# A change to a kernel

A Trainium2 kernel in raw Bass. Each change is traced through the code before it is run; then its result is given, and at the end why.

## The inputs

From the reference program:

~~~python
kernel_name = 'mk_vit_tower_d2_tok_img1024_r4_e45bf7'
~~~

The reference program's inputs, by name, type and shape:

~~~text
x: float32 [32, 3, 96, 96]
L0_tok_W_lin: float32 [256, 768]
L0_tok_b_lin: float32 [256]
L0_tok_class_token: float32 [1, 1, 256]
L0_tok_position_embeddings: float32 [1, 37, 256]
L0_attn_wq: float32 [16, 64, 256]
L0_attn_wk: float32 [16, 64, 256]
L0_attn_wv: float32 [16, 64, 256]
L0_attn_wo: float32 [256, 1024]
L0_ffn_w1: float32 [256, 1024]
L0_ffn_b1: float32 [1024]
L0_ffn_w2: float32 [1024, 256]
L0_ffn_b2: float32 [256]
L1_attn_Wq: float32 [256, 1024]
L1_attn_Wk: float32 [256, 1024]
L1_attn_Wv: float32 [256, 1024]
L1_attn_Wo: float32 [1024, 256]
L1_attn_bo: float32 [256]
L1_ffn_gate_weight: float32 [8, 256]
L1_ffn_w1: float32 [8, 1024, 256]
L1_ffn_b1: float32 [8, 1024]
L1_ffn_w2: float32 [8, 256, 1024]
L1_ffn_b2: float32 [8, 256]
~~~

## The kernel

This version passes the check below. Parts that the changes do not touch are left out, as marked.

~~~python
from contextlib import ExitStack
import concourse.bass as bass
from concourse import mybir
F32 = mybir.dt.float32
F32R = mybir.dt.float32r
BF16 = mybir.dt.bfloat16
I32 = mybir.dt.int32
ALU = mybir.AluOpType
ACT = mybir.ActivationFunctionType
AX_X = mybir.AxisListType.X
P = 128
B, C, IMG, PATCH = 32, 3, 96, 16
SIDE = IMG // PATCH
TOK = SIDE * SIDE + 1
D = 256
KD = D // P
KF = C * PATCH * PATCH // P
HEADS, DH = 16, 64
HD = HEADS * DH
KO = HD // P
FF = 1024
KH = FF // P
E = 8
TOPK = 4 * 256 * 6
NLOG = B * TOK * E
GI = 3
GW = GI * TOK + 1
MASK_ROWS = TOK + GI
NG = -(-B // GI)
NTOK = [min(GI, B - g * GI) * TOK for g in range(NG)]
T = (NG - 1) * GW + NTOK[-1]
GC = 3
CW = GC * GW
NC = -(-NG // GC)
CHUNKS = [(c * CW, min(CW, T - c * CW)) for c in range(NC)]
GROWS = DH + E
TC = B * TOK
MW = 2 * -(-TC // (2 * NC))
MCHUNKS = [(c * MW, min(MW, TC - c * MW)) for c in range(NC)]
TM = GI * TOK
GROUPS = [list(range(c * GC, min((c + 1) * GC, NG))) for c in range(NC)]
PACKED = [(GROUPS[c][0] * TM, sum(NTOK[g] for g in GROUPS[c])) for c in range(NC)]
RCUT = [a // 2 * 2 for a, w in PACKED] + [TC]
RCHUNKS = [(RCUT[c], RCUT[c + 1] - RCUT[c]) for c in range(NC)]
TURNED = [[g for g in range(NG) if RCUT[c] < g * TM + NTOK[g] <= RCUT[c + 1]] for c in range(NC)]
QH = 4
UNITS = [(c, half, g) for c in range(NC) for half in range(2) for g in GROUPS[c]]
NUNIT = len(UNITS)
LAST = [max(u for u in range(NUNIT) if UNITS[u][0] == c) for c in range(NC)]
LN_ORDER = [(0, 0)] + [(i + n, j) for i in (0, 2) for c in range(NC) for n, j in ((0, c + 1), (1, c - 1))
                       if 0 <= j < NC] + [(1, NC - 1), (2, 0), (3, NC - 1)]
LN_ORDER.sort(key=lambda nc: (nc[0] // 2, 2 * (nc[1] - 1) + 4 * (nc[0] % 2) + nc[0] % 2))
LN_WHOLE = ((0, 0), (1, NC - 1), (2, 0), (3, NC - 1))
EPS = 1e-5
UNIT = 256.0
MAGIC = 1.5 * 2.0 ** 23
KNOT = 64.0
MAGIC_F = MAGIC / KNOT
MAGIC_Y = MAGIC / UNIT
MAGIC_F_BITS = 0x48400000
KNOT_BITS = int(KNOT) - 1
BL = 32
BIG = 3.4028234663852886e38
S_POS = 0
S_CLS = S_POS + KD * TOK
S_BLIN = S_CLS + KD
S_BO = S_BLIN + KD
# ... lines 68 to 71 left out
S_GATE = S_B2M + KD * E
S_END = S_GATE + KD * E
SPLITS = 4
NP = KH * NC // 2
PIECE = KD * 1024
WSLOTS = 4
def vit_tower(nc, x, w_lin, weights, small, ident_in, mask_in, b1_in, out):
    with ExitStack() as ctx:
        def sb(name, shape, dt=F32):
            return ctx.enter_context(nc.sbuf_tensor(name, shape, dt))
        def sem(name):
            return ctx.enter_context(nc.semaphore(name))
# ... lines 84 to 125 left out
        bank = {n: ctx.enter_context(nc.psum_tensor(n, [P, 512], F32))
                for n in ("D0", "D1", "S0", "S1", "T0", "T1", "O0", "O1")}
        BD = [bank["D0"], bank["D1"]]
        BS = [bank["S0"], bank["S1"]]
        BT = [bank["T0"], bank["T1"]]
        BO = [bank["O0"], bank["O1"]]
        BH = BD + BS
        BF = BS + BD
        BJ = BD + [BO[1]]
        BLN = BT[1]
# ... lines 136 to 210 left out
        gt_ready = sem("gt_ready")
        gb_mm = sem("gb_mm")
        gb_act = sem("gb_act")
        m1_mm = sem("m1_mm")
        m_gelu = sem("m_gelu")
        m_high = sem("m_high")
        m_hid = sem("m_hid")
        m2_mm = sem("m2_mm")
        m_y = sem("m_y")
        h_moe = sem("h_moe")
        stored = sem("stored")
        FIRST_W = 1 + NC
        NSTART = FIRST_W + 2
        LATE_W = FIRST_W + 4
        NPIECE = FIRST_W + len(weights)
        W2_FF = FIRST_W + 5
        V_ATTN0 = FIRST_W + 2
        RING = [0, 1] + [i for i in range(FIRST_W, NPIECE) if i not in (V_ATTN0, W2_FF)]
        def past(i):
            return 1 if i > W2_FF else 0
        def ring(i):
            return RING.index(i)
        def piece_split(i):
            if i == FIRST_W + 9:
                return (pool_split, 3)
            if i >= LATE_W:
                return (dve_split, i - LATE_W + 1 - past(i) - (i > FIRST_W + 9))
            return (start_split, i + 1) if i < NSTART else (pool_split, i - NSTART + 1)
        def slot(j):
            return (j if j < 6 else j + 3) % WSLOTS
        def piece_place(i):
            if i == 0:
                return [wslot[:, WSLOTS - 1, k, 0:KF * D] for k in range(2)]
            if i < FIRST_W:
                c = i - 1
                return [hid[:, c % 2, k, 0:KF * CHUNKS[c][1]] for k in range(2)]
            return [wslot[:, slot(i - FIRST_W), k, :] for k in range(2)]
        def piece_raw(i):
            if 2 <= i <= 3:
                n = KF * CW
                return work[:, :, :].rearrange("p m n -> p (m n)")[:, (i - 2) * n:(i - 2) * n + piece_size(i)]
            if i == 4:
                return vbuf[:, :, :].rearrange("p s n -> p (s n)")[:, 0:piece_size(i)]
            if i == V_ATTN0:
                return w2f[:, :]
            return raw[:, ring(i) % 2, 0:piece_size(i)]
        def landed(eng, i):
            if i == V_ATTN0:
                eng.wait_ge(v0_in, 16)
            elif 2 <= i <= 4:
                eng.wait_ge(patch_in[i - 2], 16)
            else:
                k = ring(i)
                eng.wait_ge(raw_in[k % 2], 16 * (k // 2 + 1))
        def w_half(t, k):
            n = KF * D // 2
            return t[:, k * n:(k + 1) * n]
        def x0_half(t, k):
            n = KF * CHUNKS[0][1] // 2
            return t[:, k * n:(k + 1) * n]
        def x1_half(t, k):
            n = KF * CHUNKS[1][1] // 2
            return t[:, k * n:(k + 1) * n]
        def piece_size(i):
            return KF * D if i == 0 else KF * CHUNKS[i - 1][1] if i < FIRST_W else PIECE
        def place_free(i):
            if i < FIRST_W:
                return (emb_mm, KD * (i - 2)) if i >= 3 else None
            j = i - FIRST_W
            if j < WSLOTS - 1:
                return None
            return [(emb_mm, KD * NC),
                    (qk_mm[0], 16 * NC - 4), None, (qk_mm[0], 16 * NC), (v_mm[0], NUNIT), (out_mm[0], KD * NC),
                    (ff1_mm, KH * NC), (qk_mm[1], 16 * NC - 4), (qk_mm[1], 16 * NC), (v_mm[1], NUNIT),
                    (out_mm[1], KD * NC),
                    ][j - 3] if j < 14 else ((m1_mm, m2_mm)[j % 2], (KH, KD)[j % 2] * NC * ((j - 14) // 2 + 1))
        W_QKVO = [0, 6]
        W_FF, W_MOE = 4, 10
        def weight(j, k, width):
            return wslot[:, slot(j), k, :].rearrange("p (a n) -> p a n", n=width)
        def wait_weight(eng, j):
            eng.wait_ge(*piece_split(FIRST_W + j))
        def v_half(u):
            return vbuf[:, u // 2 % 2, u % 2 * 512:(u % 2 + 1) * 512]
        def cols(g):
            return slice(g * GW, g * GW + NTOK[g])
        def packed(g):
            return slice(g * TM, g * TM + NTOK[g])
        def span(n, c):
            return PACKED[c] if n == 3 else CHUNKS[c]
        def ff_bufs(p):
            w = CHUNKS[2 * p // KH][1]
            def pair(t, k):
                return t[:, 2 * k * CW:2 * (k + 1) * CW].rearrange("p (i n) -> p i n", i=2)
            if p % 3 == 0:
                three = [ffs[:, 2 * k:2 * k + 2, :] for k in range(3)]
            elif p % 3 == 1:
                three = ([pair(probs[:, :, :].rearrange("p s n -> p (s n)"), k) for k in range(2)]
                         + [pair(probsT[:, :, :].rearrange("p s n -> p (s n)"), 0)])
            else:
                flat = vbuf[:, :, :].rearrange("p s n -> p (s n)")
                three = [pair(flat, k) for k in range(3)]
            return [t[:, :, 0:w] for t in three]
        def ff_rows(p):
            c, m = 2 * p // KH, 2 * p % KH
            return work[:, KH * (c % 2) + m:KH * (c % 2) + m + 2, 0:CHUNKS[c][1]]
        def moe_add(pool, e, c, dc):
            a, w = MCHUNKS[c]
            j = (e * NC + c) * KD + dc
            pool.wait_ge(m_y, j + 1)
            if j >= KD * NC:
                pool.wait_ge(h_moe, j - KD * NC + 1)
            nc.gpsimd.tensor_tensor(h[:, dc, a:a + w], h[:, dc, a:a + w], moe_y(j)[:, 0:w],
                                    ALU.add).then_inc(h_moe, 1)
        def moe_first(pool, j):
            c, dc = j // KD, j % KD
            a, w = MCHUNKS[c]
            pool.wait_ge(gb_act, PLACE[0, c] + 1)
            pool.wait_ge(m_y, j + 1)
            y = moe_y0(j)[:, 0:w]
            nc.gpsimd.tensor_tensor(y, y, moe_gate(0, c)[:, 0:w], ALU.mult).then_inc(y0_gated, 1)
            pool.wait_ge(y0_gated, j + 1)
            nc.gpsimd.tensor_tensor(h[:, dc, a:a + w], h[:, dc, a:a + w], y, ALU.add).then_inc(h_moe, 1)
        SPREAD = [(e, c) for e in [1, 0] + list(range(2, E)) for c in range(NC)]
        PLACE = {ec: i for i, ec in enumerate(SPREAD)}
        def spread_at(e, c, m):
            if e == 1 and c == 2:
                return m
            return PLACE[e, m // 2] if e >= 2 and c == 1 and m % 2 else None
        def moe_y0(j):
            return vbuf[:, j // 3, j % 3 * CW:(j % 3 + 1) * CW] if j < 6 else probs[:, j - 6, 0:CW]
        def moe_hid(s, k):
            j, m, w = s // KH, s % KH, MCHUNKS[s // KH % NC][1]
            return hid[:, j % 2, k, m * CW:m * CW + w]
        def moe_g(s):
            return work[:, s % 4, :]
        def moe_y(j):
            return work[:, 4 + j % 4, :]
        def moe_gate(e, c):
            return work[:, 8 + (e % 2) * NC + c, :]
        def heads_out(k, c, half, a, nt):
            m = QH * half
            return hid[:, c % 2, k, :].rearrange("p (m n) -> p m n", n=CW)[:, m:m + QH, a:a + nt]
        def out_pair(nt):
            return BO[0][:, 0:QH * GW].rearrange("p (m n) -> p m n", n=GW)[:, :, 0:nt]
        def halves(n, c):
            return sum((n, k) not in LN_WHOLE for k in range(c + 1))
        def before(n, c):
            i = LN_ORDER.index((n, c))
            return LN_ORDER[i - 1] if i else None
        def tail_weight(l):
            return (FIRST_W + W_FF, FIRST_W + 6) if l == 0 else (FIRST_W + W_MOE, FIRST_W + W_MOE + 1)
        def place_in_half(u):
            c, half, g = UNITS[u]
            return GROUPS[c].index(g), len(GROUPS[c])
        def qk_blocks(u):
            if u >= NUNIT:
                return []
            c, half, g = UNITS[u]
            if half == 1 and c + 1 == NC:
                return []
            p, n = place_in_half(u)
            first = 16 * c + 8 * (half + 1)
            return list(range(first + 8 * p // n, first + 8 * (p + 1) // n))
        def values_last(u):
            p, n = place_in_half(u) if u < NUNIT else (0, 0)
            return p == n - 1 and len(qk_blocks(u)) > 0 and out_due(u) is None
        def blocks_first(u):
            if out_due(u) is not None:
                return 0
            return len(qk_blocks(u)) if values_last(u) else 1
        def out_due(u):
            return LAST.index(u - 2) if u - 2 in LAST else None
        def ln_unit(p):
            return p if out_due(p - 1) is not None else p - 1
        def ln_due(l, u):
            for p in (u, u + 1):
                if not 0 <= p < NUNIT or u >= NUNIT or place_in_half(p)[0] > 0 or ln_unit(p) != u:
                    continue
                c, half, g = UNITS[p]
                n, chunk = 2 * l + half, c - 1 if half else c + 1
                if 0 <= chunk < NC:
                    return (n, chunk)
            return None
        def job_names():
            names = [("qk", i) for i in range(8)]
            for u in range(NUNIT + 2):
                if u < NUNIT:
                    names.append(("v", u))
                blocks = [("qk", i) for i in qk_blocks(u)]
                if out_due(u) is not None:
                    blocks = [("out", KD * out_due(u) + dc) for dc in range(KD)] + blocks
                names += blocks
            return {name: i for i, name in enumerate(names)}, names
        JOB, JOBS = job_names()
        def job_bank(kind, i):
            return BJ[JOB[kind, i] % 3]
        def out_bank(l, i):
            return BT[0] if (l, i) == (0, KD * NC - 1) else job_bank("out", i)
        def job_bank_free(l, kind, i):
            j = JOB[kind, i] - 3
            if j < 0:
                if l == 0:
                    return (h_set, KD * (NC - 1) + j + 4) if j + 3 < KD else None
                return (ff_t, KH * NC + j + 2) if j + 3 < KD else (ff2_ev, KD * NC)
            old, k = JOBS[j]
            return ({"qk": qk_act, "v": v_dve, "out": h_attn}[old][l], k + 1)
        def qk_row(i):
            half, k = i // 8 % 2, i % 8
            return KO * (k // QH) + QH * half + k % QH
        block = ctx.enter_context(nc.Block())
        @block.sync
        def _(sp):
            for i in range(NPIECE):
                if i == V_ATTN0:
                    sp.dma_start(w2f[:, :], weights[i - FIRST_W]).then_inc(v0_in, 16)
                    continue
                if i == W2_FF:
                    sp.wait_ge(*piece_split(V_ATTN0))
                    sp.dma_start(w2f[:, :], weights[i - FIRST_W]).then_inc(w2_in, 16)
                    continue
                if i >= FIRST_W:
                    sp.wait_ge(*piece_split(RING[ring(i) - 2]))
                if i == 0:
                    src = w_lin
                elif i < FIRST_W:
                    a, w = CHUNKS[i - 1]
                    src = x[:, :, a:a + w]
                else:
                    src = weights[i - FIRST_W]
                dst = piece_raw(i)
                if i == 0:
                    n, w0 = KF // 2, CHUNKS[0][1]
                    sp.dma_start(w_half(dst, 0), w_half(src, 0)).then_inc(w_in, 16)
                    sp.dma_start(x0_half(piece_raw(1), 0).rearrange("p (k n) -> p k n", k=n),
                                 x[:, 0:n, 0:w0]).then_inc(x0_in, 16)
                    dst, src = w_half(dst, 1), w_half(src, 1)
                if i == 2:
                    n = KF // 2
                    sp.dma_start(x1_half(dst, 0).rearrange("p (k n) -> p k n", k=n),
                                 src[:, 0:n, :]).then_inc(x1_in, 16)
                    dst, src = x1_half(dst, 1).rearrange("p (k n) -> p k n", k=n), src[:, n:KF, :]
                elif i == 1:
                    n = KF // 2
                    dst, src = x0_half(dst, 1).rearrange("p (k n) -> p k n", k=n), src[:, n:KF, :]
                elif 0 < i < FIRST_W:
                    dst = dst.rearrange("p (k n) -> p k n", k=KF)
                sp.dma_start(dst, src).then_inc(patch_in[i - 2] if 2 <= i <= 4 else raw_in[ring(i) % 2], 16)
                if i == 1:
                    sp.dma_start(prm[:, :], small).then_inc(small_in, 16)
                if i == 2:
                    sp.dma_start(ident[:, :], ident_in).then_inc(mats_in, 16)
                    sp.dma_start(maska[:, :, :], mask_in).then_inc(mats_in, 16)
                    sp.dma_start(b1row[0:1, :], b1_in).then_inc(mats_in, 16)
                    sp.dma_start(b1row[BL:BL + 1, :], b1_in).then_inc(mats_in, 16)
            for c, (a, w) in enumerate(MCHUNKS):
                sp.wait_ge(h_moe, KD * NC * (E - 1) + KD * (c + 1))
                sp.dma_start(out[:, :, a:a + w], h[:, :, a:a + w]).then_inc(stored, 16)
            sp.wait_ge(stored, 16 * NC)
        @block.gpsimd
        def _(pool):
            nc.gpsimd.memset(mean_w[:, :], 1.0 / D).then_inc(consts, 1)
            nc.gpsimd.memset(c_eps[:, :], EPS).then_inc(consts, 1)
            nc.gpsimd.memset(one_r[:, :].bitcast(F32), 1.0).then_inc(consts, 1)
            nc.gpsimd.memset(b1r[:, :].bitcast(F32), 0.0).then_inc(consts, 1)
            nc.gpsimd.memset(c_magic[:, :], MAGIC).then_inc(consts, 1)
            nc.gpsimd.memset(c_knot0[:, :], -MAGIC / UNIT).then_inc(consts, 1)
            nc.gpsimd.memset(c_knot1[:, :], (KNOT - MAGIC) / UNIT).then_inc(consts, 1)
            def split(i):
                pool.wait_ge(high_ready, i + 1 - past(i))
                if i == V_ATTN0:
                    pool.wait_ge(*piece_split(i - 1))
                high, low = piece_place(i)
                nc.gpsimd.tensor_tensor(low, piece_raw(i), high.bitcast(F32), ALU.subtract).then_inc(pool_split, 1)
            def out_quarter(l, k):
                i = FIRST_W + W_QKVO[l] + 3
                pool.wait_ge(high_ready, i + 1 - past(i))
                if k == 0 and l == 0:
                    pool.wait_ge(*piece_split(FIRST_W + 2))
                high, low = piece_place(i)
                sl = slice(k * PIECE // SPLITS, (k + 1) * PIECE // SPLITS)
                nc.gpsimd.tensor_tensor(low[:, sl], piece_raw(i)[:, sl], high.bitcast(F32)[:, sl],
                                        ALU.subtract).then_inc(pool_split if k == SPLITS - 1 else pool_part, 1)
            def normalise(l):
                for q in range(2 * NUNIT):
                    nt, k = NTOK[UNITS[q // 2][2]], QH * (q % 4)
                    pr = probs[0:nt, q % 4, :].rearrange("p (h n) -> p h n", h=QH)[:, :, 0:nt]
                    rb = rsum[0:nt, k:k + QH].rearrange("p (h n) -> p h n", n=1).to_broadcast([nt, QH, nt])
                    pool.wait_ge(s_inv[l], q + 1)
                    nc.gpsimd.tensor_tensor(pr, pr, rb, ALU.mult).then_inc(p_norm[l], 1)
                    if q % 2 and q // 2 < SPLITS:
                        out_quarter(l, q // 2)
            split(V_ATTN0)
            normalise(0)
            normalise(1)
            for e in range(1, E):
                for c in range(NC):
                    if e == 1 and c == 0:
                        for j in range(KD * NC):
                            moe_first(pool, j)
                    for dc in range(KD):
                        moe_add(pool, e, c, dc)
        def split_products(pe, psum, w, xs, n, last_sem, between=None, first=True):
            k = 0
            for i in range(n):
                (wh, wl), (xh, xl) = w(i), xs(i)
                for a, b in ((wh, xh), (wh, xl), (wl, xh)):
                    mm = pe.matmul(psum, a, b, start=(first and k == 0), stop=(k == 3 * n - 1))
                    k += 1
                if between is not None and i == n // 2 - 1:
                    between()
            mm.then_inc(last_sem, 1)
        @block.tensor
        def _(pe):
            def hidden(slot, kk, a, w):
                return [hid[:, slot, k, kk * CW + a:kk * CW + a + w] for k in range(2)]
            def normed(kk, sl):
                return [xn[:, k, kk, sl] for k in range(2)]
            def embed_part(c, dc, ks, first, last):
                a, w = CHUNKS[c]
                wl = [wslot[:, WSLOTS - 1, k, 0:KF * D].rearrange("p (a n) -> p a n", n=D) for k in range(2)]
                for i in ks:
                    (wh, ww) = [t[:, i, dc * P:(dc + 1) * P] for t in wl]
                    (xh, xl) = [hid[:, c % 2, k, i * w:(i + 1) * w] for k in range(2)]
                    for a, b in ((wh, xh), (wh, xl), (ww, xh)):
                        mm = pe.matmul(BD[dc][:, 0:w], a, b, start=first, stop=(last and i == KF - 1 and a is ww))
                        first = False
                if last:
                    mm.then_inc(emb_mm, 1)
            def embed(c, dc):
                if dc == 0:
                    pe.wait_ge(*piece_split(1 + c))
                pe.wait_ge(h_set, KD * (c - 1) + dc + 1)
                embed_part(c, dc, range(KF), True, True)
            NORMED = [h_set, h_attn[0], h_ff, h_attn[1]]
# ... lines 546 to 572 left out
            ROUTER_BANK = [BO[0], BT[0], BS[1], BO[1]]
            def router(c):
                a, w = RCHUNKS[c]
                if c == 0:
                    pe.wait_ge(params, 6)
                pe.wait_ge(ln_out[3], c + 1)
                split_products(pe, ROUTER_BANK[c][0:GROWS, 0:w],
                               lambda i: [gateR[:, k, i, :] for k in range(2)],
                               lambda i: normed(i, slice(a, a + w)), KD, lt_mm)
            def turn_logits(c):
                pe.wait_ge(lt_out, max(c, 1) + 1)
                for g in TURNED[c]:
                    mm = pe.transpose(BT[0][0:NTOK[g], g * E:(g + 1) * E], logT[0:E, packed(g)], ident[0:E, 0:E])
                mm.then_inc(log_mm, 1)
# ... lines 587 to 618 left out
            def attention(l, n):
                q_w, k_w, v_w, o_w = (W_QKVO[l] + i for i in range(4))
                def take_bank(kind, i):
                    if job_bank_free(l, kind, i):
                        pe.wait_ge(*job_bank_free(l, kind, i))
                def keep_busy(kind, i, n):
                    take_bank(kind, i)
                    for _ in range(n):
                        pe.matmul(job_bank(kind, i)[:, 0:P], mean_w[:, :], mean_w[:, :], start=True, stop=True)
# ... lines 628 to 640 left out
                def project_v(u):
                    c, half, g = UNITS[u]
                    if u == 0:
                        wait_weight(pe, v_w)
                    take_bank("v", u)
                    split_products(pe, job_bank("v", u)[0:NTOK[g], :],
                                   lambda i: normed(i, cols(g)),
                                   lambda i: [weight(v_w, k, HD)[:, i, half * 512:(half + 1) * 512]
                                              for k in range(2)], KD, v_mm[l])
                def scores(u):
                    c, half, g = UNITS[u]
                    nt, a = NTOK[g], g * GW - CHUNKS[c][0]
                    if u == 0:
                        pe.wait_ge(mats_in, 64)
                    if place_in_half(u)[0] == 0:
                        pe.wait_ge(qk_act[l], 16 * c + 8 * (half + 1))
                    if u >= 1:
# ... lines 658 to 666 left out
                def transposes(q):
                    nt = NTOK[UNITS[q // 2][2]]
                    pe.wait_ge(p_norm[l], q + 1)
                    if q >= 1:
                        pe.wait_ge(t_dve[l], q)
                    for i in range(QH):
                        mm = pe.transpose(BT[0][0:nt, i * GW:i * GW + nt],
                                          probs[0:nt, q % 4, i * GW:i * GW + nt], ident[0:nt, 0:nt])
                    mm.then_inc(t_mm[l], 1)
# ... lines 676 to 706 left out
                for u in range(NUNIT + 2):
                    blocks, due = qk_blocks(u), out_due(u)
                    if u < NUNIT:
                        scores(u)
# ... lines 711 to 730 left out
                    elif u == NUNIT and l == 0:
                        ff_up1(1)
                    elif u > 0 and due is None and not blocks:
                        keep_busy(*ahead, 4)
                    if due is not None:
                        project_out(due, 0)
                    else:
# ... lines 738 to 743 left out
                    if l == 0 and u == NUNIT + 1:
                        ff_up1(4)
                        ff_up1(5)
                    if due is not None:
                        project_out(due, 1)
                    if l == 1 and u == NUNIT + 1:
# ... lines 750 to 799 left out
            def sum_counts(i):
                pe.wait_ge(cnt_ready, i + 1)
                pe.matmul(BT[1][:, 0:1], mean_w[:, :], count[:, i % 2:i % 2 + 1], start=True,
                          stop=True).then_inc(cnt_mm, 1)
            def moe_up(e, c):
# ... lines 805 to 809 left out
                for m in range(KH):
# ... lines 811 to 826 left out
                    if s == 6:
                        turn_logits(3)
                    if spread_at(e, c, m) is not None:
                        spread_gate(spread_at(e, c, m))
                    n = e * NC + c
# ... lines 832 to 837 left out
            def spread_gate(i):
                e, c = SPREAD[i]
                a, w = MCHUNKS[c]
                if i == 0:
                    pe.wait_ge(gt_ready, 1)
                    pe.wait_ge(gt_pick, 2)
                if i >= 2:
                    pe.wait_ge(gb_act, i - 1)
                pe.matmul(BT[i % 2][:, 0:w], pick[:, e:e + 1].to_broadcast([P, P]), gateT[:, a:a + w],
                          start=True, stop=True).then_inc(gb_mm, 1)
# ... lines 848 to 870 left out
        def _(act):
            def high_part(i):
                landed(act, i)
                if place_free(i):
                    act.wait_ge(*place_free(i))
                nc.scalar.activation(piece_place(i)[0], piece_raw(i), ACT.Copy).then_inc(high_ready, 1)
# ... lines 877 to 892 left out
            def square(n, c):
                w = span(n, c)[1]
                act.wait_ge(ln_xc[n], c + 1)
                if before(n, c):
                    n0, c0 = before(n, c)
                    act.wait_ge(ln_var[n0], c0 + 1)
                nc.scalar.activation(sq[:, :, 0:w], xc[:, :, 0:w], ACT.Square).then_inc(ln_sq[n], 1)
            def inv_root(n, c):
                w = span(n, c)[1]
                act.wait_ge(ln_var[n], c + 1)
                if before(n, c):
                    n0, c0 = before(n, c)
                    act.wait_ge(ln_out[n0], c0 + 1)
                nc.scalar.activation(rt[:, 0:w], BLN[:, 0:w], ACT.Ln,
                                     bias=c_eps[:, 0:1]).then_inc(ln_ln[n], 1)
                act.wait_ge(ln_ln[n], c + 1)
                nc.scalar.activation(rs[:, 0:w], rt[:, 0:w], ACT.Exp, scale=-0.5).then_inc(ln_rs[n], 1)
            def attention(l):
                def move_q(i):
                    w, row = CHUNKS[i // 16][1], qk_row(i)
                    act.wait_ge(qk_mm[l], i + 1)
                    nc.scalar.activation(work[:, row, 0:w], job_bank("qk", i)[:, 0:w], ACT.Copy,
                                         scale=DH ** -0.5 if row < KO else 1.0).then_inc(qk_act[l], 1)
                def exps(q):
                    nt = NTOK[UNITS[q // 2][2]]
                    for i in range(QH):
                        k = QH * (q % 4) + i
                        act.wait_ge(s_max[l], QH * q + i + 1)
                        nc.scalar.activation(probs[0:nt, q % 4, i * GW:i * GW + nt],
                                             probs[0:nt, q % 4, i * GW:i * GW + nt], ACT.Exp,
                                             bias=negmax[0:nt, k:k + 1], scale=-1.0,
                                             accum_out=sums[0:nt, k:k + 1]).then_inc(s_exp[l], 1)
                def high_out(u):
                    c, half, g = UNITS[u]
                    nt, a = NTOK[g], g * GW - CHUNKS[c][0]
                    act.wait_ge(o_mm[l], u + 1)
                    if c >= 2:
                        act.wait_ge(out_mm[l], KD * (c - 1))
                    nc.scalar.activation(heads_out(0, c, half, a, nt), out_pair(nt),
                                         ACT.Copy).then_inc(o_high[l], 1)
# ... lines 933 to 936 left out
                for u in range(NUNIT + 1):
                    blocks, due = qk_blocks(u), out_due(u)
                    if ln_due(l, u - 2):
                        inv_root(*ln_due(l, u - 2))
# ... lines 941 to 964 left out
            def ff_load(s):
                v = ff_bufs(s // 2)[0][:, s % 2, :]
                act.wait_ge(ff1_mm, s + 1)
                if s // 2 >= 3:
                    act.wait_ge(ff_q, s // 2 - 2)
                nc.scalar.activation(v, BF[s % 4][:, 0:CHUNKS[s // KH][1]], ACT.Identity,
                                     bias=c_magic[:, 0:1], scale=UNIT).then_inc(ff_t, 1)
            def ff_knots(p):
                v, y1, y0 = ff_bufs(p)
                act.wait_ge(ff_knot, p + 1)
                if p >= 3:
                    act.wait_ge(ff_hid, 2 * (p - 2))
                nc.scalar.activation(y0, y1, ACT.Gelu, bias=c_knot0[:, 0:1], scale=1.0 / UNIT).then_inc(ff_y0, 1)
                act.wait_ge(ff_y0, p + 1)
                nc.scalar.activation(y1, y1, ACT.Gelu, bias=c_knot1[:, 0:1], scale=1.0 / UNIT).then_inc(ff_y1, 1)
# ... lines 980 to 1000 left out
            def spread(i):
                e, c = SPREAD[i]
                w = MCHUNKS[c][1]
                act.wait_ge(gb_mm, i + 1)
                if e >= 2:
                    act.wait_ge(m_y, KD * ((e - 2) * NC + c + 1))
                nc.scalar.activation(moe_gate(e, c)[:, 0:w], BT[i % 2][:, 0:w], ACT.Copy).then_inc(gb_act, 1)
            for s in range(E * NC * KH):
# ... lines 1009 to 1022 left out
                nc.scalar.activation(moe_hid(s, 0), BH[s % 4][:, 0:w], ACT.Gelu_apprx_tanh,
                                     bias=bias).then_inc(m_high, 1)
                if spread_at(e, c, m) is not None:
                    spread(spread_at(e, c, m))
        @block.vector
        def _(dve):
            done = [0]
            def tick(ins):
                done[0] += 1
                ins.then_inc(dve_line, 1)
                return done[0]
            def link(ins):
                dve.wait_ge(dve_line, tick(ins))
            def low_part(i):
                dve.wait_ge(high_ready, i + 1)
                high, low = piece_place(i)
                nc.vector.tensor_tensor(low, piece_raw(i), high.bitcast(F32), ALU.subtract).then_inc(start_split, 1)
            def low_quarter(i, k):
                dve.wait_ge(high_ready, i + 1 - past(i))
                high, low = piece_place(i)
                sl = slice(k * PIECE // SPLITS, (k + 1) * PIECE // SPLITS)
                nc.vector.tensor_tensor(low[:, sl], piece_raw(i)[:, sl], high.bitcast(F32)[:, sl],
                                        ALU.subtract).then_inc(dve_split if k == SPLITS - 1 else dve_part, 1)
            def set_h(c, dc):
                dve.wait_ge(emb_mm, KD * c + dc + 1)
                for g in GROUPS[c]:
                    ni = NTOK[g] // TOK
                    a = g * GW - CHUNKS[c][0]
                    ins = nc.vector.tensor_tensor(
                        h[:, dc, cols(g)].rearrange("p (i n) -> p i n", n=TOK),
                        BD[dc][:, a:a + NTOK[g]].rearrange("p (i n) -> p i n", n=TOK),
                        addT[:, dc:dc + 1, :].to_broadcast([P, ni, TOK]), ALU.add)
                ins.then_inc(h_set, 1)
            def center(n, c):
                a, w = span(n, c)
                dve.wait_ge(ln_mean[n], c + 1)
                if before(n, c):
                    n0, c0 = before(n, c)
                    dve.wait_ge(ln_out[n0], c0 + 1)
                mean = BLN[:, 0:w].rearrange("p (a n) -> p a n", a=1).to_broadcast([P, KD, w])
                nc.vector.tensor_tensor(xc[:, :, 0:w], h[:, :, a:a + w], mean,
                                        ALU.subtract).then_inc(ln_xc[n], 1)
            def add_halves(n, c):
                a, w = span(n, c)
                dve.wait_ge((h_set, h_attn[0], h_ff, h_attn[1])[n], KD * (c + 1))
                n0, c0 = before(n, c)
                dve.wait_ge(ln_var[n0], c0 + 1)
                nc.vector.tensor_tensor(sq[:, 0, 0:w], h[:, 0, a:a + w], h[:, 1, a:a + w],
                                        ALU.add).then_inc(ln_sum[n], 1)
            def add_squares(n, c):
                w = span(n, c)[1]
                dve.wait_ge(ln_sq[n], c + 1)
                nc.vector.tensor_tensor(sq[:, 0, 0:w], sq[:, 0, 0:w], sq[:, 1, 0:w],
                                        ALU.add).then_inc(ln_sum2[n], 1)
            def newton(n, c):
                w = span(n, c)[1]
                dve.wait_ge(ln_rs[n], c + 1)
                r, t = rs[:, 0:w], rt[:, 0:w]
                link(nc.vector.scalar_tensor_tensor(t, BLN[:, 0:w], EPS, r, ALU.add, ALU.mult))
                link(nc.vector.scalar_tensor_tensor(t, t, -0.5, r, ALU.mult, ALU.mult))
                nc.vector.scalar_tensor_tensor(r, t, 1.5, r, ALU.add, ALU.mult).then_inc(ln_root[n], 1)
            def scale(n, c):
                w = span(n, c)[1]
                dve.wait_ge(ln_root[n], c + 1)
                x2 = xc[:, :, 0:w]
                rb = rs[:, 0:w].rearrange("p (a n) -> p a n", a=1).to_broadcast([P, KD, w])
                return tick(nc.vector.tensor_tensor(x2, x2, rb, ALU.mult))
            def apply(n, c):
                place(n, c, scale(n, c))
            def place(n, c, scaled):
                a, w = span(n, c)
                x2 = xc[:, :, 0:w]
                dve.wait_ge(dve_line, scaled)
                link(nc.vector.tensor_copy(xn[:, 0, :, a:a + w], x2))
                nc.vector.tensor_tensor(xn[:, 1, :, a:a + w], x2, xn[:, 0, :, a:a + w].bitcast(F32),
                                        ALU.subtract).then_inc(ln_out[n], 1)
            def finish(n, c):
                newton(n, c)
                apply(n, c)
            def low_x0(k):
                dve.wait_ge(*((high_ready, 2) if k else (x0_high, 1)))
                high, low = piece_place(1)
                nc.vector.tensor_tensor(x0_half(low, k), x0_half(piece_raw(1), k), x0_half(high.bitcast(F32), k),
                                        ALU.subtract).then_inc(start_split if k else x0_low, 1)
            def low_x1(k):
                dve.wait_ge(*((high_ready, 3) if k else (x1_high, 1)))
                high, low = piece_place(2)
                nc.vector.tensor_tensor(x1_half(low, k), x1_half(piece_raw(2), k), x1_half(high.bitcast(F32), k),
                                        ALU.subtract).then_inc(start_split if k else x1_low, 1)
            def low_w(k):
                dve.wait_ge(*((high_ready, 1) if k else (w_high, 1)))
                high, low = piece_place(0)
                nc.vector.tensor_tensor(w_half(low, k), w_half(piece_raw(0), k), w_half(high.bitcast(F32), k),
                                        ALU.subtract).then_inc(start_split if k else w_low, 1)
            low_w(0)
            low_x0(0)
            low_w(1)
            low_x0(1)
            dve.wait_ge(small_in, 16)
            pos = prm[:, S_POS:S_CLS].rearrange("p (k n) -> p k n", k=KD)
            for k in range(KD):
                nc.vector.tensor_scalar(addT[:, k, 1:TOK], pos[:, k, 1:TOK], prm[:, S_BLIN + k:S_BLIN + k + 1],
                                        None, ALU.add).then_inc(params, 1)
            nc.vector.tensor_tensor(addT[:, :, 0], pos[:, :, 0], prm[:, S_CLS:S_BLIN], ALU.add).then_inc(params, 1)
            nc.vector.memset(pick[:, :].bitcast(F32), 0.0).then_inc(gt_pick, 1)
            nc.vector.memset(h[:, :, 0:(NG - 1) * GW].rearrange("p k (g n) -> p k g n", n=GW)[:, :, :, GW - 1:GW],
                             0.0)
            dve.wait_ge(params, 3)
            set_h(0, 0)
            low_x1(0)
            set_h(0, 1)
            low_x1(1)
            low_part(3)
            set_h(1, 0)
            center(0, 0)
            set_h(1, 1)
            low_part(4)
            set_h(2, 0)
            low_part(FIRST_W)
            newton(0, 0)
            set_h(2, 1)
            apply(0, 0)
            set_h(3, 0)
            set_h(3, 1)
            low_part(FIRST_W + 1)
            def clear_gaps():
                dve.wait_ge(emb_mm, KD * NC)
                nc.vector.memset(
                    hid[:, :, :, :].rearrange("p s k (m n) -> p (s k m) n", n=GW)[:, :, GW - 1:GW].bitcast(F32), 0.0)
            def prepare_high(k):
                if k == 0:
                    dve.wait_ge(gt_pick, 1)
                    for row in (0, DH):
                        ins = nc.vector.tensor_copy(pick[row:row + E, :], ident[row:row + E, row:row + E])
                    ins.then_inc(gt_pick, 1)
                    dve.wait_ge(consts, 7)
                row = k * BL
                nc.vector.tensor_copy(b1r[row:row + 1, :], b1row[row:row + 1, :]).then_inc(b1_ready, 1)
            def prepare_low(k):
                dve.wait_ge(b1_ready, 2)
                part = slice(k * FF // 2, (k + 1) * FF // 2)
                low = b1r[BL:BL + 1, part]
                nc.vector.tensor_tensor(low, b1row[BL:BL + 1, part], low.bitcast(F32), ALU.subtract).then_inc(b1_ready, 1)
            def move_logits(c):
                a, w = RCHUNKS[c]
                dve.wait_ge(lt_mm, c + 1)
                nc.vector.tensor_copy(logT[:, a:a + w], (BO[0], BT[0], BS[1], BO[1])[c][0:GROWS, 0:w]).then_inc(lt_out, 1)
            def prepare_gates():
                dve.wait_ge(ff1_mm, KH * NC)
                nc.vector.memset(gateT[:, :].bitcast(F32), 0.0).then_inc(params, 1)
                dve.wait_ge(params, 4)
                gate_w = prm[:, S_GATE:S_END].rearrange("p (k e) -> p k e", k=KD)
                for row in (0, DH):
                    ins = nc.vector.tensor_copy(gateR[:, 0, :, row:row + E], gate_w)
                ins.then_inc(params, 1)
                dve.wait_ge(params, 5)
                for row in (0, DH):
                    ins = nc.vector.tensor_tensor(gateR[:, 1, :, row:row + E], gate_w,
                                                  gateR[:, 0, :, row:row + E].bitcast(F32), ALU.subtract)
                ins.then_inc(params, 1)
            def place_at(l, u):
                if u < 0:
                    return u + 3
                c, half, g = UNITS[u]
                return u + 3 if place_in_half(u)[0] == len(GROUPS[c]) - 1 and u + 3 < NUNIT else u + 2
            def attention(l):
                def move_v(u):
                    c, half, g = UNITS[u]
                    dve.wait_ge(v_mm[l], u + 1)
                    if u >= 4:
                        dve.wait_ge(o_mm[l], u - 3)
                    nc.vector.tensor_copy(v_half(u)[0:NTOK[g], :], job_bank("v", u)[0:NTOK[g], :]).then_inc(v_dve[l], 1)
                def row_max(q):
                    nt = NTOK[UNITS[q // 2][2]]
                    dve.wait_ge(s_mm[l], q // 2 + 1)
                    if q == 0:
                        dve.wait_ge(mats_in, 64)
                    if q >= 4:
                        dve.wait_ge(t_mm[l], q - 3)
                    for i in range(QH):
                        k = QH * (q % 4) + i
                        nc.vector.tensor_tensor_reduce(
                            probs[0:nt, q % 4, i * GW:i * GW + nt], BS[q % 2][0:nt, i * GW:i * GW + nt],
                            maska[0:nt, l, 0:nt], -1.0, BIG, ALU.add, ALU.min,
                            negmax[0:nt, k:k + 1]).then_inc(s_max[l], 1)
                def invert_sums(q):
                    nt, k = NTOK[UNITS[q // 2][2]], QH * (q % 4)
                    dve.wait_ge(s_exp[l], QH * (q + 1))
                    nc.vector.reciprocal(rsum[0:nt, k:k + QH], sums[0:nt, k:k + QH]).then_inc(s_inv[l], 1)
                def move_t(q):
                    nt = NTOK[UNITS[q // 2][2]]
                    dve.wait_ge(t_mm[l], q + 1)
                    if q >= 2:
                        dve.wait_ge(o_mm[l], q // 2)
                    nc.vector.tensor_copy(
                        probsT[0:nt, q % 2, :].rearrange("p (h n) -> p h n", h=QH)[:, :, 0:nt],
                        BT[0][0:nt, 0:QH * GW].rearrange("p (h n) -> p h n", h=QH)[:, :, 0:nt],
                    ).then_inc(t_dve[l], 1)
                def low_out(u):
                    c, half, g = UNITS[u]
                    nt, a = NTOK[g], g * GW - CHUNKS[c][0]
                    dve.wait_ge(o_high[l], u + 1)
                    nc.vector.tensor_tensor(heads_out(1, c, half, a, nt), out_pair(nt),
                                            heads_out(0, c, half, a, nt).bitcast(F32),
                                            ALU.subtract).then_inc(o_low[l], 1)
                def add_out(c, dc):
                    a, w = CHUNKS[c]
                    dve.wait_ge(out_mm[l], KD * c + dc + 1)
                    ps = out_bank(l, KD * c + dc)
                    if l == 0:
                        ins = nc.vector.tensor_tensor(h[:, dc, a:a + w], ps[:, 0:w], h[:, dc, a:a + w], ALU.add)
                    else:
                        b = PACKED[c][0]
                        full = w // GW * GW
                        def grid(t, at):
                            return t[:, at:at + full].rearrange("p (g n) -> p g n", n=GW)[:, :, 0:TM]
                        bias = prm[:, S_BO + dc:S_BO + dc + 1]
                        n = full // GW * TM
                        ins = nc.vector.scalar_tensor_tensor(
                            h[:, dc, b:b + n].rearrange("p (g n) -> p g n", n=TM), grid(ps, 0), bias,
                            grid(h[:, dc, :], a), ALU.add, ALU.add)
                        if full < w:
                            link(ins)
                            ins = nc.vector.scalar_tensor_tensor(
                                h[:, dc, b + n:b + n + w - full], ps[:, full:w], bias,
                                h[:, dc, a + full:a + w], ALU.add, ALU.add)
                    ins.then_inc(h_attn[l], 1)
                if l == 0:
                    clear_gaps()
                else:
                    for k in range(SPLITS):
                        low_quarter(FIRST_W + 8, k)
                add_halves(*ln_due(l, -1))
                center(*ln_due(l, -1))
                for u in range(NUNIT + 2):
                    due = out_due(u)
                    if u < NUNIT:
                        row_max(2 * u)
                    if 0 <= u - 1 < NUNIT:
                        move_t(2 * u - 2)
                    if u < NUNIT:
                        row_max(2 * u + 1)
                    if u >= 1 and values_last(u - 1):
                        low_out(u - 2)
                    if l == 0 and NUNIT - 2 <= u < NUNIT:
                        low_quarter(FIRST_W + W_FF, 3 * (u - (NUNIT - 2)))
                    if u < NUNIT:
                        invert_sums(2 * u)
                    if 0 <= u - 1 < NUNIT:
                        move_t(2 * u - 1)
                    if u < NUNIT:
                        move_v(u)
                        invert_sums(2 * u + 1)
                    if ln_due(l, u - 3) and place_at(l, u - 3) == u:
                        place(*ln_due(l, u - 3), scaled)
                    if l == 0 and u == NUNIT + 1:
                        break
                    if due is not None:
                        add_out(due, 0)
                    if ln_due(l, u):
                        center(*ln_due(l, u))
                    if ln_due(l, u - 1) and ln_due(l, u - 1) not in LN_WHOLE:
                        add_squares(*ln_due(l, u - 1))
                    if ln_due(l, u - 2):
                        newton(*ln_due(l, u - 2))
                    if 0 <= u - 1 < NUNIT and not values_last(u):
                        low_out(u - 1)
                    if l == 0 and u == NUNIT:
                        ff_find(0)
                        ff_part(0)
                    if l == 1 and u == NUNIT + 1:
                        move_logits(0)
                    if due is not None:
                        add_out(due, 1)
                    if ln_due(l, u - 2):
                        scaled = scale(*ln_due(l, u - 2))
                    if ln_due(l, u - 2) and place_at(l, u - 2) == u:
                        place(*ln_due(l, u - 2), scaled)
                    if ln_due(l, u + 1):
                        add_halves(*ln_due(l, u + 1))
                    if l == 0 and u in (3, 4):
                        prepare_high(u - 3)
                    if l == 0 and u in (6, 9):
                        prepare_low(u // 3 - 2)
                    if l == 1 and u == 4:
                        prepare_gates()
                    if l == 0 and u == NUNIT - 2:
                        low_quarter(FIRST_W + W_FF, 1)
                        low_quarter(FIRST_W + W_FF, 2)
                    if l == 0 and u == NUNIT:
                        low_quarter(FIRST_W + 6, 0)
                        low_quarter(FIRST_W + 6, 1)
                    if l == 1 and NUNIT - 2 <= u <= NUNIT:
                        k = 2 * (u - (NUNIT - 2))
                        for k in (k, k + 1):
                            low_quarter(tail_weight(l)[k // SPLITS], k % SPLITS)
                return add_out
            def ff_find(p):
                v, kn, y0 = ff_bufs(p)
                dve.wait_ge(ff_t, 2 * p + 2)
                if p >= 3:
                    dve.wait_ge(ff_lin, p - 2)
                nc.vector.tensor_scalar(kn.bitcast(I32), v.bitcast(I32), -1 - KNOT_BITS, None,
                                        ALU.bitwise_and).then_inc(ff_knot, 1)
            def ff_part(p):
                v, kn, y0 = ff_bufs(p)
                dve.wait_ge(ff_knot, p + 1)
                nc.vector.tensor_scalar(v.bitcast(I32), v.bitcast(I32), KNOT_BITS, MAGIC_F_BITS, ALU.bitwise_and,
                                        ALU.bitwise_or).then_inc(ff_frac, 1)
            def ff_slope(p):
                v, y1, y0 = ff_bufs(p)
                dve.wait_ge(ff_y1, p + 1)
                nc.vector.tensor_tensor(y1, y1, y0, ALU.subtract).then_inc(ff_dy, 1)
            def ff_line(p):
                v, dy, y0 = ff_bufs(p)
                dve.wait_ge(ff_dy, p + 1)
                dve.wait_ge(ff_frac, p + 1)
                nc.vector.scalar_tensor_tensor(v, v, MAGIC_F, dy, ALU.subtract, ALU.mult).then_inc(ff_lin, 1)
            def ff_sum(p):
                v, dy, y0 = ff_bufs(p)
                dve.wait_ge(ff_lin, p + 1)
                nc.vector.tensor_tensor(y0, y0, v, ALU.add).then_inc(ff_q, 1)
            def ff_round(p):
                v, dy, y0 = ff_bufs(p)
                dve.wait_ge(ff_q, p + 1)
                c = 2 * p // KH
                if c >= 2:
                    dve.wait_ge(ff2_mm, KD * (c - 1))
                nc.vector.tensor_scalar(ff_rows(p), y0, MAGIC_Y, MAGIC_Y, ALU.add, ALU.subtract).then_inc(ff_hid, 2)
            def ff_out1(c, dc):
                a, w = CHUNKS[c]
                dve.wait_ge(ff2_mm, KD * c + dc + 1)
                t = probs[:, :, :].rearrange("p s n -> p (s n)")[:, 4 * CW:4 * CW + w]
                nc.vector.tensor_scalar(t, BO[dc][:, 0:w], prm[:, S_B2F + dc:S_B2F + dc + 1], MAGIC_Y, ALU.add,
                                        ALU.add).then_inc(ff2_ev, 1)
                dve.wait_ge(ff2_ev, KD * c + dc + 1)
                nc.vector.scalar_tensor_tensor(h[:, dc, a:a + w], t, MAGIC_Y, h[:, dc, a:a + w], ALU.subtract,
                                               ALU.add).then_inc(h_ff, 1)
                dve.wait_ge(h_ff, KD * c + dc + 1)
            add_out = attention(0)
            for p in range(1, NP + 2):
                if p <= NP:
                    ff_slope(p - 1)
                if p >= 2:
                    ff_round(p - 2)
                if p < NP:
                    ff_find(p)
                if p <= NP:
                    ff_line(p - 1)
                if p < NP:
                    ff_part(p)
                if p <= NP:
                    ff_sum(p - 1)
                if p == 1:
                    low_quarter(FIRST_W + 6, 2)
                    low_quarter(FIRST_W + 6, 3)
                if p in (1, 2):
                    add_out(NC - 1, p - 1)
                if p == 3:
                    center(1, 3)
                if p == 9:
                    finish(1, 3)
                if p in (7, 11, 15):
                    ff_out1(p // 4 - 1, 0)
                if p in (10, 14):
                    ff_out1(p // 4 - 2, 1)
                if p == 3 * KH // 2:
                    center(2, 0)
            newton(2, 0)
            ff_out1(NC - 2, 1)
            apply(2, 0)
            for dc in range(KD):
                ff_out1(NC - 1, dc)
            for k in range(SPLITS):
                low_quarter(FIRST_W + 7, k)
            attention(1)
            move_logits(1)
            center(3, 3)
            move_logits(2)
            dve.wait_ge(o_mm[1], NUNIT)
            for t, value in ((logits, BIG), (keys, BIG)):
                last = tick(nc.vector.memset(t, value))
            dve.wait_ge(dve_line, last)
            full = (NG - 1) * E
            def start_search():
                dve.wait_ge(log_mm, NC)
                link(nc.vector.tensor_copy(logits[0:NTOK[0], 0:full], BT[0][0:NTOK[0], 0:full]))
                link(nc.vector.tensor_copy(logits[0:NTOK[-1], full:], BT[0][0:NTOK[-1], full:NG * E]))
                link(nc.vector.memset(found[:, :], 0))
            def search(i):
                if i > 0:
                    judge(i - 1)
                if i == 32:
                    return
                if i > 0:
                    bit = 31 - i
                    link(nc.vector.tensor_scalar(tryb[:, :], found[:, :], 1 << bit, None, ALU.bitwise_or))
                src, than = (logits, 0.0) if i == 0 else (keys, tryb[:, 0:1].bitcast(F32))
                nc.vector.tensor_scalar(below, src[:, :], than, None, ALU.is_lt, ALU.add,
                                        accum_out=count[:, i % 2:i % 2 + 1]).then_inc(cnt_ready, 1)
            def judge(i):
                bit = 31 - i
                dve.wait_ge(cnt_mm, i + 1)
                total = BT[1][:, 0:1]
                if i == 0:
                    link(nc.vector.tensor_scalar(sign[:, :], total, TOPK / D, -2.0, ALU.is_ge, ALU.mult))
                    link(nc.vector.tensor_scalar(sign[:, :], sign[:, :], 1.0, None, ALU.add))
                    link(nc.vector.tensor_scalar(rank[:, :], sign[:, :], (2 * TOPK - NLOG - 1) / (2 * D),
# ... lines 1431 to 1438 left out
            def gate():
                link(nc.vector.tensor_scalar(kth[:, :], found[:, :].bitcast(F32), sign[:, 0:1], None, ALU.mult))
                nc.vector.scalar_tensor_tensor(logT, logT, kth[0:GROWS, 0:1], logT, ALU.is_ge,
                                               ALU.mult).then_inc(gt_gate, 1)
            def gate_high():
                dve.wait_ge(gt_gate, 1)
                nc.vector.tensor_copy(gateT[0:GROWS, 0:TC], logT).then_inc(gt_high, 1)
            def gate_low():
                dve.wait_ge(gt_high, 1)
                low = gateT[DH:GROWS, 0:TC]
                nc.vector.tensor_tensor(low, logT[DH:GROWS, :], low.bitcast(F32), ALU.subtract).then_inc(gt_ready, 1)
            def moe_low(s):
                w = MCHUNKS[s // KH % NC][1]
                dve.wait_ge(m_gelu, s + 1)
                dve.wait_ge(m_high, s + 1)
                nc.vector.tensor_tensor(moe_hid(s, 1), moe_g(s)[:, 0:w], moe_hid(s, 0).bitcast(F32),
                                        ALU.subtract).then_inc(m_hid, 1)
            def moe_out(e, c):
                for dc in range(KD):
                    moe_out1(e, c, dc)
# ... lines 1459 to 1514 left out
    def rows(a):
        k = a.shape[0] // P
        return a.reshape(k, P, -1).transpose(1, 0, 2).reshape(P, -1)
# ... lines 1518 to 1544 left out
def kernel(**inputs):
# ... lines 1546 to 1550 left out
    args = {n: nc.dram_tensor(n, a.shape, F32, kind="ExternalInput").ap() for n, a in arrays.items()}
    out = nc.dram_tensor("out", (P, KD, TC), F32, kind="ExternalOutput").ap()
# ... lines 1553 to 1560 left out
~~~

## The check

Each version is built for the chip and then run in the instruction-level simulator with its race detector on. The run must end, and the outputs must be finite and agree with the reference within bounds. A version can fail by a data race, a semaphore race, a deadlock, NaN or inf, wrong values, a read of memory that it has not written, or a refusal by the build. The simulator fills memory that was never written with NaN and refuses most reads of bytes that still belong to an earlier tile.

## Change 1, to the kernel above

~~~diff
--- before.py
+++ after.py
@@ -373,8 +373,7 @@
             first = 16 * c + 8 * (half + 1)
             return list(range(first + 8 * p // n, first + 8 * (p + 1) // n))
         def values_last(u):
-            p, n = place_in_half(u) if u < NUNIT else (0, 0)
-            return p == n - 1 and len(qk_blocks(u)) > 0 and out_due(u) is None
+            return u < NUNIT and len(qk_blocks(u)) > 0 and out_due(u) is None
         def blocks_first(u):
             if out_due(u) is not None:
                 return 0
~~~

### Trace

1. The diff has one hunk, in `values_last(u)`. It drops `p == n - 1`, so the predicate becomes `u < NUNIT`, nonempty `qk_blocks(u)` and no `out_due(u)`. Its direct users are `blocks_first` and two guards around `low_out` on Vector. The objects involved are BO[0], `hid`, `o_high`, `o_low` and the job banks BJ.

2. Constants: TOK=37, NG=11, GW=112, CW=336, NC=4. GROUPS are [0,1,2], [3,4,5], [6,7,8], [9,10]. NUNIT=22, LAST=[5,11,17,21], so `out_due` is set at u=7, 13, 19 and 23. NTOK is 111 for the first ten groups and 74 for the last. T=1194, and the chunk widths are 336, 336, 336 and 186.

3. Which units change? For u=0: c=0, half=0, p=0, n=3, first=8, so the blocks are range(8, 8+8//3)=[8,9], which is nonempty. `out_due(0)` tests -2 in LAST and gives None. The old predicate was false because 0 != 2; the new one is true. The same flip happens at u=1 and u=3. At u=7 `out_due` keeps it false. The last half has empty blocks (half 1 of c=3, u=20 and 21), so those stay false.

4. Does the job order break? `job_names` lists "v" and then the blocks without calling `values_last`, so JOB numbers and bank rotation are unchanged. `blocks_first` now returns all the blocks for more units. The PE lines that use it are left out. No conclusion is drawn from them.

5. Is each `low_out` still issued once? At iteration u, `not values_last(u)` issues `low_out(u - 1)`. Otherwise iteration u+1 issues `low_out(u - 2)` with its own u, which is the same unit. For a middle trip with `values_last(3)` true, iteration 3 skips unit 2 and iteration 4 issues `low_out(2)`. Near project_out, `values_last(6)` is true, so `low_out(5)` comes early in iteration 7, ahead of `add_out(due, 0)`. The interior pairing holds.

6. The first trip does not have that symmetry. The late guard is `if u >= 1 and values_last(u - 1): low_out(u - 2)`, while the normal guard requires `0 <= u - 1`. At u=1, `values_last(0)` is now true, so `low_out(-1)` is issued. No unit -1 was ever postponed. Formerly `values_last(0)` was false and this call could not occur.

7. What does `low_out(-1)` do? `UNITS[-1]` is Python's last element, (3, 1, 10). nt=74 and a=1120-1008=112. Its wait is `dve.wait_ge(o_high[l], u + 1)` with value 0, already met. It reads `out_pair(74)` in BO[0] and `heads_out(0, 3, 1, 112, 74)`, writes `heads_out(1, ...)`, and increments `o_low`.

8. Have the `hid` bytes been written? The operand is slot 1, k=0, m=4..7. Its column starts are 1344+112=1456, then 1792, 2128 and 2464. Earlier writers of slot 1 are the patch pieces: chunk 1 fills 6*336=2016 columns and chunk 3 fills 6*186=1116. Columns 2128:2202 and 2464:2538 lie beyond both. `clear_gaps` writes only each column GW-1 of 112; 2128=19*112, so the 74 columns end before its gap. `high_out` for c=1 or c=3 comes much later. These bytes are unwritten at layer 0, u=1.

9. And BO[0]? The printed users are attention output, ff_out1 and the router. `move_t(1)` follows `low_out(-1)` on Vector, so unit 0's full output cannot exist yet. Whether `values` starts its first half after `move_t(0)`, overlapping this read, depends on left-out lines. The bank has no completed writer for these columns in the printed code.

10. Second effect: the extra increment puts `o_low` one ahead for the whole layer. `low_out(0)` takes it to 2 instead of 1. A PE wait meant for `low_out(u)` can then pass after `low_out(u - 1)`, letting BO[0] be overwritten or a low half be read too soon. The exact waits are in left-out `values` and `project_out`, so this race is likely but comes later than iteration 1's read.

11. Could a hang come first? At u=1 Vector reaches the stray call after `move_t(0)` and `row_max(3)`, neither of which needs the new placement. The stray wait is for 0. No blocked edge precedes it in the printed Vector code.

12. Forecast: the stray `low_out(-1)` reads never-written `hid` columns (and BO[0] with no completed producer) on every schedule, which comes ahead of the possible races from the shifted `o_low`. An unwritten read is expected first; a race report is the main alternative.

Verdict before the run: it reads memory that it has not written, or goes out of bounds (chance of passing: 3 in 100).

### Result

The version read memory that it had not written, or went out of bounds.

~~~text
RuntimeError: Attempt to read data for psum tensor O0 (id: 7) accessed memory that's partially uninitialized
~~~

## Trying a fix

Step 6 found this fault: the dropped position test makes `values_last(0)` true. The message's O0 is the PSUM bank read by `out_pair(74)` in `low_out(-1)`. Requiring `0 < u` in the predicate corrects every user, while later units keep the new placement.

~~~diff
--- before.py
+++ after.py
@@ -374,5 +374,5 @@
             return list(range(first + 8 * p // n, first + 8 * (p + 1) // n))
         def values_last(u):
-            return u < NUNIT and len(qk_blocks(u)) > 0 and out_due(u) is None
+            return 0 < u < NUNIT and len(qk_blocks(u)) > 0 and out_due(u) is None
         def blocks_first(u):
             if out_due(u) is not None:
~~~

At u=1 the late guard is false, so no unit -1 is processed and `o_low` counts from zero. Unit 0 is then handled once, at u=2. The main remaining risk is a deadlock or race in left-out Tensor or Scalar lines, especially at u=18, whose four blocks exceed the three job banks, or where `low_out` moves next to `project_out`. Those orders resemble the working units, which favours passing. Chance of passing: 73 in 100.

The patched version passed the check.

The run confirms that the unwritten read is gone and that the new placement of later units passes, u=18 included; the patched version was not run on a chip. The patch cures the fault. It gives up the change at u=0: `blocks_first(0)` is 1 again, not 2. Raising the bound to `u >= 2` in `if u >= 1 and values_last(u - 1)` would also remove the call `low_out(-1)`; left-out lines depend on the new placement at u=0 too. The forecast's risk in left-out lines was a guess.

## Why change 1 failed

The rule comes from the check: a Vector read of bytes that nothing has written is refused. Before the change, `p == n - 1` kept the predicate false at u=0, and so protected a late guard whose own bound, `u >= 1`, lets `u - 2` be -1.

A chip would likely be harmed too (not run). The extra `o_low` increment can let a count be met one unit early. The Trainium skill's PSUM page also says that a Vector read beside a TensorE write in one bank and quadrant raises an error. The PE waits are left out, so neither effect is pinned.

The trace in hindsight. The forecast before the run rested on the right cause: step 6 decided it, with the late guard reaching `low_out(-1)`, and step 7 added the wait for 0. Step 12 puts `hid` first and `BO[0]` in brackets; the message names only `O0`, so the `hid` read of step 8 was not reported. The result settles step 9's doubt whether `O0` was fully written. Steps 9 and 10 lean on the left-out `values` and `project_out`, and the `o_low` race was never reported. The patched version lacks that shift of the count, since the extra increment goes with the call.

To carry over. When a predicate that postpones work is widened, run the first trip where it turns true and check that the catch-up guard has something postponed. A unit index of -1 picks the last unit and turns a wait for `u + 1` into a wait for 0.
